# A change to a kernel

A Trainium2 kernel in raw Bass. Each change is traced through the code before it is run; then its result is given, and at the end why.

## The inputs

From the reference program:

~~~python
kernel_name = 'mk_conv_seq_d4_conv_nchw128_e1eb27'
~~~

The reference program's inputs, by name, type and shape:

~~~text
x: float32 [4, 128, 64, 64]
L0_conv_q_w: float32 [128, 128]
L0_conv_q_b: float32 [128]
L0_conv_v_w: float32 [128, 128]
L0_conv_v_b: float32 [128]
L0_conv_lw1_w: float32 [32, 128]
L0_conv_lw1_b: float32 [32]
L0_conv_lw2_w: float32 [1, 32]
L0_conv_lw2_b: float32 [1]
L0_conv_bw1_w: float32 [32, 128]
L0_conv_bw1_b: float32 [32]
L0_conv_bw2_w: float32 [1, 32]
L0_conv_bw2_b: float32 [1]
L0_conv_lin_w: float32 [128, 128, 3, 3]
L0_conv_lin_b: float32 [128]
L1_conv_W_in: float32 [128, 256]
L1_conv_K_conv: float32 [128, 1, 3, 3]
L1_conv_b_conv: float32 [128]
L1_conv_gamma: float32 [128]
L1_conv_beta: float32 [128]
L1_conv_W_dt: float32 [128, 136]
L1_conv_b_dt: float32 [136]
L1_conv_W_dtr: float32 [8, 128]
L1_conv_b_dtr: float32 [128]
L1_conv_A_log: float32 [128, 64]
L1_conv_D_param: float32 [128]
L1_conv_W_out: float32 [128, 128]
L2_conv_Wf: float32 [1, 128]
L2_conv_bf: float32 [1]
L2_conv_Wg: float32 [1, 128]
L2_conv_bg: float32 [1]
L2_conv_Wh: float32 [128, 128]
L2_conv_bh: float32 [128]
L3_conv_Win: float32 [512, 128]
L3_conv_conv_w: float32 [256, 1, 4]
L3_conv_conv_b: float32 [256]
L3_conv_Wx: float32 [40, 256]
L3_conv_Wdt: float32 [256, 8]
L3_conv_bdt: float32 [256]
L3_conv_A_log: float32 [256, 16]
L3_conv_D: float32 [256]
L3_conv_Wout: float32 [128, 256]
L3_conv_gn_w: float32 [128]
L3_conv_gn_b: float32 [128]
~~~

## The kernel

This version passes the check below. Parts that the changes do not touch are left out, as marked.

~~~python
from contextlib import ExitStack
import numpy as _np
import concourse.bass as bass
from concourse import mybir
F32 = mybir.dt.float32
BF16 = mybir.dt.bfloat16
ALU = mybir.AluOpType
ACT = mybir.ActivationFunctionType
AX = mybir.AxisListType
B, C, H, W = 4, 128, 64, 64
N = H * W
T = N // 128
BANK = 512
# ... lines 14 to 16 left out
    at, out = 0, {}
# ... lines 18 to 21 left out
MID = C // 4
# ... lines 23 to 25 left out
def sparse_attention_layer(nc, x, w, weights_in, first_in, rest_in):
    CH = 1024
# ... lines 28 to 37 left out
    with ctx:
        sb = lambda name, shape, dt=F32: ctx.enter_context(nc.sbuf_tensor("l0_" + name, shape, dt))
        sem = lambda name: ctx.enter_context(nc.semaphore("l0_" + name))
        wt = lambda name: w[:, L0_AT[name]]
        ident, ones = wt("ident"), wt("ones")
# ... lines 43 to 66 left out
        ps = ctx.enter_context(nc.psum_tensor("l0_ps", [128, 8, BANK], F32))
# ... lines 68 to 92 left out
        def _(pe):
# ... lines 94 to 99 left out
            with pe.Fori(0, B) as b:
# ... lines 101 to 126 left out
                for t in range(T):
                    p, at = t // 4 % 2, t // 8 * BANK + t % 4 * 128
                    own = slice(2 * MID * p, 2 * MID * (p + 1))
# ... lines 130 to 202 left out
        def _(act):
# ... lines 204 to 207 left out
            with act.Fori(0, B) as b:
# ... lines 209 to 220 left out
                def step(new, old, older, h):
# ... lines 222 to 231 left out
                    def copy(g):
                        act.wait_ge([even_mm, odd_mm][g % 2], (b * T + old) * (G // 2) + g // 2 + 1 + TURNED_CREDIT)
                        act.wait_ge(av_mm, (b * T + old) * G + g - 1 + AV_CREDIT)
                        nc.scalar.activation(attnT[:, g % 2, :], ps[:, 4 + g % 2, :],
                                             ACT.Copy).then_inc([even_out, odd_out][g % 2], 1)
# ... lines 237 to 242 left out
                    def out():
                        act.wait_ge(av_mm, (b * T + older) * G + G + AV_CREDIT)
                        nc.scalar.activation(y[:, ds(older * 2 + 1, 2), 1:W + 1],
                                             ps[:, 6 + h, 0:128].rearrange("p (a c) -> p a c", a=2),
                                             ACT.Copy).then_inc(o_out, 1)
# ... lines 248 to 379 left out
PARTS = 3
SEL = 32
# ... lines 382 to 386 left out
def scan_layer(nc, x, w, sel, weights_in, conv_weights):
    CH = 1024
    NC = N // CH
    NCH = B * NC
    PAIRS = S1 // 2
    BLK = CH // 128
    HS, DS, CS, XS = 4, 4, 5, 4
    ctx = ExitStack()
    with ctx:
        sb = lambda name, shape, dt=F32: ctx.enter_context(nc.sbuf_tensor("l1_" + name, shape, dt))
        sem = lambda name: ctx.enter_context(nc.semaphore("l1_" + name))
        wt = lambda name: w[:, L1_AT[name]]
        ident = wt("ident")
        half = lambda j: slice(j * BANK, (j + 1) * BANK)
# ... lines 401 to 403 left out
        hc = sb("hc", [128, CS, CH])
        decay = sb("decay", [128, DS, CH])
        xt = sb("xt", [128, XS, BANK])
        u = sb("u", [128, 2, CH])
        delta = sb("delta", [128, 2, CH])
        du = sb("du", [128, 2, CH])
        duT = sb("duT", [128, 2, BLK, 128])
# ... lines 411 to 427 left out
        ps = ctx.enter_context(nc.psum_tensor("l1_ps", [128, 8, BANK], F32))
        flat = lambda a: ps[:, a:a + 2, :].rearrange("p a b -> p (a b)")
        even_in, odd_in, y_sum = flat(0), flat(2), flat(4)
# ... lines 431 to 442 left out
        delta_ready = sem("delta_ready"); du_ready = sem("du_ready"); duT_mm = sem("duT_mm"); duT_out = sem("duT_out")
        conv_mm = sem("conv_mm"); silu_out = sem("silu_out"); g_out = sem("g_out")
        b_mm = sem("b_mm"); inp_done = sem("inp_done"); xt_ready = sem("xt_ready"); xt_mm = sem("xt_mm")
        decay_ready = sem("decay_ready"); scan_done = sem("scan_done"); kept = sem("kept")
        c_in = [sem(f"c_in_{i}") for i in range(CS)]
        hc_done = sem("hc_done"); sum_mm = sem("sum_mm"); y_out = sem("y_out"); yg_ready = sem("yg_ready")
        out_mm = sem("out_mm"); residual_done = sem("residual_done")
        def at_least(engine, signal, count):
            if count > 0:
                engine.wait_ge(signal, count)
# ... lines 453 to 458 left out
        def _(sp):
# ... lines 460 to 462 left out
            def load_row(K, q):
# ... lines 464 to 467 left out
                sp.dma_start(hc[:, unit % CS, :], rows_dram[unit:unit + 1, :].broadcast_to([128, CH]))\
                    .then_inc(c_in[unit % CS], 16)
# ... lines 470 to 477 left out
        def _(pe):
# ... lines 479 to 508 left out
            def prep_c(K, p, j):
# ... lines 510 to 513 left out
                nc.tensor.matmul(prep_ps[0:S1, :], wt("c_w"), u[:, p, half(j)], start=True, stop=True).then_inc(bc_mm, 1)
# ... lines 515 to 529 left out
            def prep_duT(K, p, j):
# ... lines 531 to 534 left out
                else:
                    pe.wait_ge(duT_out, 2 * K + 1)
# ... lines 537 to 555 left out
            def project(K, j):
# ... lines 557 to 561 left out
                elif K + 2 == NCH:
                    pe.wait_ge(duT_out, 2 * NCH)
                else:
                    pe.wait_ge(residual_done, 2 * K)
                nc.tensor.matmul(prep_ps, wt("out_w"), yg[:, half(j)], start=True, stop=True).then_inc(out_mm, 1)
            def broadcast_B(P, p):
                k = P % PAIRS
                if k == 0:
                    pe.wait_ge(stack_ready, P // PAIRS + 1)
# ... lines 571 to 583 left out
            def add_state(unit):
                K, q = divmod(unit, S1)
                if q == 0:
                    at_least(pe, y_out, K)
                pe.wait_ge(hc_done, unit + 1)
                for j in range(2):
                    ins = nc.tensor.matmul(y_sum[:, half(j)], ident, hc[:, unit % CS, half(j)], start=q == 0,
                                           stop=q == S1 - 1)
                ins.then_inc(sum_mm, 1)
# ... lines 593 to 648 left out
        def _(act):
            def u_copy(K, p, j):
# ... lines 651 to 653 left out
                nc.scalar.activation(u[:, p, half(j)], prep_ps, ACT.Identity).then_inc(u_out, 1)
            def roots(K):
# ... lines 656 to 658 left out
                nc.scalar.activation(root[:], root[:], ACT.Exp, scale=-0.5).then_inc(root_ready, 1)
# ... lines 660 to 688 left out
            def soft_exp(K, p):
# ... lines 690 to 693 left out
                nc.scalar.activation(z1[:], z1[:], ACT.Exp, scale=-1.0).then_inc(exp_ln, 1)
# ... lines 695 to 701 left out
            def duT_copy(K, p, j):
                act.wait_ge(duT_mm, 2 * K + j + 1)
                nc.scalar.activation(duT[:, p, 4 * j:4 * j + 4, :].rearrange("p t d -> p (t d)"), prep_ps,
                                     ACT.Identity).then_inc(duT_out, 1)
            def silu(K, j):
# ... lines 707 to 709 left out
                nc.scalar.activation(cg[:, half(j)], conv_ps, ACT.Silu, bias=wt("conv_b")).then_inc(silu_out, 1)
                nc.scalar.preload_act_table_set("natural_log_exp_and_others")
            def decays(unit, p):
                K, q = divmod(unit, S1)
                if q == 0:
                    act.wait_ge(delta_ready, K + 1)
                at_least(act, scan_done, unit - DS + 1)
                nc.scalar.activation(decay[:, unit % DS, :], delta[:, p, :], ACT.Exp,
                                     scale=wt("A")[:, q:q + 1]).then_inc(decay_ready, 1)
            def odd_input(P, p):
                K, k = divmod(P, PAIRS)
                if k == 0:
                    act.wait_ge(duT_out, 2 * K + 2)
                    act.wait_ge(bt_ready, K + 1)
                for hf in range(2):
                    at_least(act, xt_mm, 2 * P + hf - XS + 1)
                    for t in range(4):
                        blk = 4 * hf + t
                        ins = nc.scalar.activation(xt[:, (2 * P + hf) % XS, t * 128:(t + 1) * 128], duT[:, p, blk, :],
# ... lines 729 to 732 left out
            nc.scalar.activation(wt("A"), wt("A"), ACT.Exp).then_inc(A_ready, 1)
# ... lines 734 to 755 left out
            for K in range(NCH):
                p = K % 2
                for k in range(PAIRS):
                    P = K * PAIRS + k
                    if P + 1 < NCH * PAIRS:
                        own = p if k + 1 < PAIRS else 1 - p
                        decays(2 * P + 2, own)
                        odd_input(P + 1, own)
                        decays(2 * P + 3, own)
# ... lines 765 to 793 left out
        def _(pool):
            def squares(K, p):
                pool.wait_ge(u_out, 2 * K + 2)
                at_least(pool, delta_ready, K)
                nc.gpsimd.tensor_tensor(usq[:], u[:, p, :], u[:, p, :], ALU.mult).then_inc(squared, 1)
            def split_rest(K):
                pool.wait_ge(part_ready, 2 * K + 1)
                own = rest[0:PARTS * SEL, :]
                nc.gpsimd.tensor_tensor(own, own, part[:], ALU.subtract).then_inc(rest_ready, 1)
# ... lines 803 to 806 left out
            def soft_max(K, p):
                pool.wait_ge(exp_ln, 3 * K + 3)
                nc.gpsimd.tensor_tensor(delta[:, p, :], delta[:, p, :], z2[:], ALU.add).then_inc(low_ready, 1)
# ... lines 810 to 812 left out
            def soft_sum(K, p):
                pool.wait_ge(low_ready, 2 * K + 2)
                nc.gpsimd.tensor_tensor(delta[:, p, :], delta[:, p, :], z3[:], ALU.add).then_inc(delta_ready, 1)
            def input_rate(K, p):
                pool.wait_ge(delta_ready, K + 1)
                pool.wait_ge(u_ready, 2 * K + 2)
                nc.gpsimd.tensor_tensor(du[:, p, :], delta[:, p, :], u[:, p, :], ALU.mult).then_inc(du_ready, 1)
            def add_conv(K):
                pool.wait_ge(g_out, 2 * K + 2)
                pool.wait_ge(y_out, K + 1)
                nc.gpsimd.tensor_tensor(yg[:], yg[:], cg[:], ALU.add).then_inc(yg_ready, 1)
            def product(unit):
                pool.wait_ge(c_in[unit % CS], 16 * (unit // CS) + 16)
                pool.wait_ge(scan_done, unit + 1)
                nc.gpsimd.tensor_tensor(hc[:, unit % CS, :], h[:, unit % HS, :], hc[:, unit % CS, :],
                                        ALU.mult).then_inc(hc_done, 1)
# ... lines 829 to 835 left out
            for K in range(NCH):
                p = K % 2
                for k in range(PAIRS):
                    P = K * PAIRS + k
# ... lines 840 to 860 left out
        def _(dve):
# ... lines 862 to 873 left out
            def scale_u(K, p, j):
                dve.wait_ge(rstd_mm, 2 * K + j + 1)
                part_u = u[:, p, half(j)]
# ... lines 877 to 883 left out
            def gate_conv(K, j):
                dve.wait_ge(silu_out, 2 * K + j + 1)
                part_g = cg[:, half(j)]
                nc.vector.scalar_tensor_tensor(out=part_g, in0=conv_ps, scalar=wt("conv_b"), in1=part_g, op0=ALU.add,
                                               op1=ALU.mult).then_inc(g_out, 1)
            def add_y(K, p):
                dve.wait_ge(sum_mm, (K + 1) * S1)
                at_least(dve, out_mm, 2 * K)
                nc.vector.scalar_tensor_tensor(out=yg[:], in0=u[:, p, :], scalar=wt("D"), in1=y_sum, op0=ALU.mult,
                                               op1=ALU.add).then_inc(y_out, 1)
            def residual(K, j):
                dve.wait_ge(out_mm, 2 * K + j + 1)
                own = x[:, K * CH + j * BANK:K * CH + (j + 1) * BANK]
                nc.vector.tensor_tensor(own, own, prep_ps, ALU.add).then_inc(residual_done, 1)
            def even_input(P, p):
                if P % PAIRS == 0:
                    dve.wait_ge(du_ready, P // PAIRS + 1)
                dve.wait_ge(b_mm, P + 1)
                nc.vector.tensor_tensor(even_in, du[:, p, :], even_in, ALU.mult).then_inc(inp_done, 1)
            def scan(P, odd):
                unit = 2 * P + odd
                K, q = divmod(unit, S1)
                if odd:
# ... lines 907 to 910 left out
                dve.wait_ge(decay_ready, unit + 1)
                at_least(dve, hc_done, unit - HS + 1)
                before = carry[:, q:q + 1] if K % NC else zero[:]
                nc.vector.tensor_tensor_scan(h[:, unit % HS, :], decay[:, unit % DS, :], odd_in if odd else even_in,
# ... lines 915 to 927 left out
            nc.vector.tensor_scalar(wt("A"), wt("A"), -1.0, None, ALU.mult).then_inc(setup, 1)
# ... lines 929 to 937 left out
            for K in range(NCH):
                p = K % 2
                for k in range(PAIRS):
                    P = K * PAIRS + k
# ... lines 942 to 945 left out
                    if P + 1 < NCH * PAIRS:
                        even_input(P + 1, p if k + 1 < PAIRS else 1 - p)
# ... lines 948 to 970 left out
def rank_one_attention_layer(nc, x, w, weights_in, x_dram):
    BANK_ORDER = [*range(1, NB), 0]
    ctx = ExitStack()
    with ctx:
        sb = lambda name, shape, dt=F32: ctx.enter_context(nc.sbuf_tensor("l2_" + name, shape, dt))
        sem = lambda name: ctx.enter_context(nc.semaphore("l2_" + name))
# ... lines 977 to 991 left out
        ps = ctx.enter_context(nc.psum_tensor("l2_ps", [128, 8, BANK], F32))
# ... lines 993 to 995 left out
        exp_ready = sem("exp_ready"); hs_ready = sem("hs_ready"); tile_mm = sem("tile_mm"); sum_mm = sem("sum_mm")
# ... lines 997 to 999 left out
        def _(sp):
            for b in range(B):
                for j in range(0, NB, 2):
                    sp.wait_ge(bank_free, NB + b * NB + j + 2)
                    at = slice(b * N + j * BANK, b * N + (j + 2) * BANK)
# ... lines 1005 to 1007 left out
        def _(pe):
            pe.sem_inc(tile_mm, 2)
            pe.wait_ge(weights_in, 16)
            with pe.Fori(0, B) as b:
# ... lines 1012 to 1022 left out
                for n, j in enumerate(BANK_ORDER):
# ... lines 1024 to 1030 left out
                def tile(t, s, start=False, stop=False):
                    pe.wait_ge(hs_ready, b * T + t + 1)
                    for j in range(NB):
                        ins = nc.tensor.matmul(ps[:, j, :], hs[:, s, :], E[:, s, j * BANK:(j + 1) * BANK], start=start,
                                               stop=stop)
                        if stop:
                            ins.then_inc(sum_mm, 1)
# ... lines 1038 to 1044 left out
                pe.wait_ge(sum_mm, b * NB + NB)
                pe.sem_inc(tile_mm, 1)
        @block.scalar
        def _(act):
            act.wait_ge(weights_in, 16)
            with act.Fori(0, B) as b:
                for n, j in enumerate(BANK_ORDER):
# ... lines 1052 to 1055 left out
                with act.Fori(0, T - 1, 2) as t:
                    for s in range(2):
                        act.wait_ge(tile_mm, b * T + t + s + 1)
                        nc.scalar.activation(E[:, s, :], g[:], ACT.Exp, scale=f[:, ds(t + s, 1)],
# ... lines 1060 to 1062 left out
        def _(dve):
            dve.sem_inc(bank_free, NB)
            dve.wait_ge(weights_in, 16)
            with dve.Fori(0, B) as b:
                nc.vector.tensor_copy(xb[:], x[:, ds(b * N, N)]).then_inc(xb_ready, 1)
                for n, j in enumerate(BANK_ORDER):
# ... lines 1069 to 1085 left out
                for n, j in enumerate(BANK_ORDER):
# ... lines 1087 to 1097 left out
                for j in range(NB):
                    dve.wait_ge(sum_mm, b * NB + j + 1)
# ... lines 1100 to 1103 left out
TI = DI // 128
S3 = 16
# ... lines 1106 to 1110 left out
C_AT = ODD_AT + S3 // 2
L3_WEIGHTS = [("u_w", DI), ("z_w", DI), ("bc_w", TI * 128), ("dtr_w", DI), ("out_w", DI), ("ident", C),
              ("A", TI * S3), ("conv_b", TI), ("dtr_b", TI), ("D", TI), ("gn_w", 1), ("gn_b", 1),
              ("group_mean", C), ("below_top", 2), ("minus_one", 1)]
L3_AT, L3_WIDTH = columns(L3_WEIGHTS)
def two_way_scan_layer(nc, x_dram, w, w3, conv3, sel, weights_in, retired, out):
    L = B * N
    CH = 1024
    NCH = L // CH
    NK = 2 * NCH
    NS = NK * TI
    PAIRS = S3 // 2
    BLK = CH // 128
    HS, DS, CS, XS = 4, 4, 5, 4
    ctx = ExitStack()
    with ctx:
        sb = lambda name, shape, dt=F32: ctx.enter_context(nc.sbuf_tensor("l3_" + name, shape, dt))
        sem = lambda name: ctx.enter_context(nc.semaphore("l3_" + name))
        rows_dram = nc.dram_tensor("l3_rows_dram", [NK * S3, CH], F32, kind="Internal").ap()
# ... lines 1130 to 1132 left out
        ident = wt("ident")
        col = lambda name, i, n=1: w[:, L3_AT[name].start + i:L3_AT[name].start + i + n]
        half = lambda j: slice(j * BANK, (j + 1) * BANK)
        taps = sb("taps", [128, K3, DI])
        ring = sb("ring", [128, (HS + DS + CS) * CH])
        slots = lambda at, n: ring[:, at * CH:(at + n) * CH].rearrange("p (s n) -> p s n", s=n)
        h, decay, hc = slots(0, HS), slots(HS, DS), slots(HS + DS, CS)
        xw = sb("xw", [128, 3, CH + PAD])
        xt = sb("xt", [128, XS, BANK])
# ... lines 1142 to 1147 stand in the diff
        stack = sb("stack", [PARTS * SEL, 2, CH], BF16)
        z1, z2, z3 = (sb(f"z{i}", [128, CH]) for i in (1, 2, 3))
        yg = sb("yg", [128, 3, CH])
        rest = sb("rest", [128, CH])
        part = sb("part", [PARTS * SEL, CH], BF16)
# ... lines 1153 to 1155 left out
        carry = sb("carry", [128, TI * S3])
# ... lines 1157 to 1159 left out
        ps = ctx.enter_context(nc.psum_tensor("l3_ps", [128, 8, BANK], F32))
        flat = lambda a: ps[:, a:a + 2, :].rearrange("p a b -> p (a b)")
        even_in, odd_in, y_sum = flat(0), flat(2), flat(4)
        odd_bank = lambda hf: ps[:, 2 + hf, :]
        U, V = ps[:, 6, :], ps[:, 7, :]
# ... lines 1165 to 1168 left out
        bc_mm = sem("bc_mm"); rest_out = sem("rest_out"); part_ready = sem("part_ready"); rest_ready = sem("rest_ready")
        stack_ready = sem("stack_ready"); rows_stored = sem("rows_stored"); bt_mm = sem("bt_mm"); bt_ready = sem("bt_ready")
        delta_mm = sem("delta_mm"); delta_out = sem("delta_out"); exp_ln = sem("exp_ln")
        max_ready = sem("max_ready"); low_ready = sem("low_ready"); delta_ready = sem("delta_ready")
        du_ready = sem("du_ready"); duT_mm = sem("duT_mm"); duT_out = sem("duT_out")
# ... lines 1174 to 1179 stand in the diff
        def at_least(engine, signal, count):
            if count > 0:
                engine.wait_ge(signal, count)
        def place(K):
            d, c = divmod(K, NCH)
            return (NCH - 1 - c) * CH if d else c * CH
        forward = lambda K: K < NCH
        def keeps_before(P):
            d, i = divmod(P, NCH * TI * PAIRS)
            kept_pairs = (NCH - 1) * TI * PAIRS
# ... lines 1190 to 1194 left out
        with nc.Block() as block:
            @block.sync
            def _(sp):
# ... lines 1198 to 1206 left out
                def store_rows(K):
                    sp.wait_ge(rest_out, 2 * K + 2)
                    sp.dma_start(rows_dram[K * S3:(K + 1) * S3, :], rest[C_AT:C_AT + S3, :]).then_inc(rows_stored, 16)
                def load_c(S, q):
                    K = S // TI
                    unit = S * S3 + q
                    if q == 0 and S % TI == 0:
                        sp.wait_ge(rows_stored, 16 * K + 16)
# ... lines 1215 to 1220 stand in the diff
                    sp.dma_start(gate_dram[:, e * L + place(K):e * L + place(K) + CH], gate[:, e, :])\
                        .then_inc(gate_stored, 16)
                def load_gate(S):
                    K, e = divmod(S, TI)
                    sp.wait_ge(gated_ready, S - 1)
# ... lines 1226 to 1234 left out
                    sp.wait_ge(recon_ready, 2 * K + 2)
                    sp.dma_start(recon_dram[:, place(K):place(K) + CH], recon[:]).then_inc(recon_stored, 16)
                sp.dma_start(w, w3).then_inc(weights_in, 16)
                sp.dma_start(conv_rows, conv3).then_inc(weights_in, 16)
# ... lines 1239 to 1244 stand in the diff
                        load_c(S, q)
                        if q == 2 and e == 1 and K + 1 < NK:
                            store_rows(K + 1)
                        if q == 3 and e == 0 and K > 1:
                            store_recon(K - 2)
                        if q == 4 and e == 0 and 3 <= K + 2 < NK:
                            load_x(K + 2)
                        if q == 6 and not forward(K):
# ... lines 1253 to 1258 stand in the diff
                load_recon(NK - 1)
                store_recon(NK - 1)
                sp.wait_ge(recon_stored, 16 * NK)
            @block.tensor
            def _(pe):
                def conv(n, some):
# ... lines 1265 to 1269 left out
                    for k in some:
                        at = j * BANK + (k if forward(K) else PAD - k)
                        ins = nc.tensor.matmul([U, V][j], taps[:, k, e * 128:(e + 1) * 128], xw[:, K % 3, at:at + BANK],
# ... lines 1273 to 1275 left out
                def project_z(S, j):
                    K, e = divmod(S, TI)
                    at = PAD + j * BANK
                    nc.tensor.matmul([V, U][j], col("z_w", e * 128, 128), xw[:, K % 3, at:at + BANK], start=True,
                                     stop=True).then_inc(z_mm, 1)
                def project_bc(K, j):
                    pe.wait_ge(u_out, 4 * K + 3 + j)
                    for e in range(TI):
                        ins = nc.tensor.matmul([U, V][j], col("bc_w", e * 128, 128), u[:, K % 2, e, half(j)],
                                               start=e == 0, stop=e == TI - 1)
                    ins.then_inc(bc_mm, 1)
                def turn_B(K):
                    pe.wait_ge(rest_out, 2 * K + 2)
                    for t in range(BLK):
                        ins = nc.tensor.transpose(V[:, t * SEL:(t + 1) * SEL], rest[DT_AT:128, t * 128:(t + 1) * 128],
                                                  w[DT_AT:128, L3_AT["ident"].start + DT_AT:L3_AT["ident"].stop])
                    ins.then_inc(bt_mm, 1)
                def project_delta(T, j):
                    e = T % TI
                    nc.tensor.matmul([V, U][j], w[DT_AT:DT_AT + R3, L3_AT["dtr_w"].start + e * 128:L3_AT["dtr_w"].start + (e + 1) * 128],
                                     rest[DT_AT:DT_AT + R3, half(j)], start=True, stop=True).then_inc(delta_mm, 1)
                def turn_du(T, j):
                    pe.wait_ge(du_ready, T + 1)
                    for t in range(4):
                        at = j * BANK + t * 128
                        ins = nc.tensor.transpose([V, U][j][:, t * 128:(t + 1) * 128], du[:, T % 2, at:at + 128], ident)
                    ins.then_inc(duT_mm, 1)
                def project_out(K, j):
                    pe.wait_ge(gated_ready, 2 * K + 2)
                    for e in range(TI):
                        ins = nc.tensor.matmul([U, V][j], col("out_w", e * 128, 128), yg[:, (K * TI + e) % 3, half(j)],
                                               start=e == 0, stop=e == TI - 1)
                    ins.then_inc(out_mm, 1)
                def broadcast_B(P):
                    S, r = divmod(P, PAIRS)
# ... lines 1311 to 1314 left out
                    for j in range(2):
                        ins = nc.tensor.matmul(even_in[:, half(j)], sel[:, r * 128:(r + 1) * 128], stack[:, K % 2, half(j)],
                                               start=True, stop=True)
                    ins.then_inc(b_mm, 1)
                def turn_back(P):
                    at_least(pe, scan_done, 2 * P)
                    for hf in range(2):
                        pe.wait_ge(xt_ready, 2 * P + hf + 1)
                        for t in range(4):
# ... lines 1324 to 1338 stand in the diff
                    more = S + 1 < NS
                    if r == 0 and more:
                        pe.wait_ge(duT_out, 2 * S + 2)
                        if e == 1:
                            pe.wait_ge(rest_out, 2 * K + 4)
                        elif K > 1:
# ... lines 1345 to 1360 left out
                    if r in (3, 4) and n < 4 * NK:
                        if r == 3 and forward(K):
                            pe.wait_ge(gate_out, 2 * S + 1)
                        elif r == 3 and e == 1:
# ... lines 1365 to 1369 left out
                    if r == 5:
                        if forward(K):
                            pe.wait_ge(gate_out, 2 * S + 2)
                        elif n < 4 * NK:
                            pe.wait_ge(u_out, n + 1)
                        elif more:
                            pe.wait_ge(delta_out, 2 * S + 4)
                    if r == 6 and more:
                        if n < 4 * NK:
                            pe.wait_ge(u_out, n + 2)
                        elif e == 1:
# ... lines 1381 to 1387 left out
                    if r == 7 and more:
                        pe.wait_ge(duT_out, 2 * S + 3)
# ... lines 1390 to 1405 left out
                for n in (4, 5):
                    conv(n, range(K3))
                pe.wait_ge(u_out, 6)
                for j in range(2):
                    turn_du(0, j)
# ... lines 1411 to 1425 stand in the diff
            @block.scalar
            def _(act):
                def silu_u(n):
                    K, e, j = n // 4, n // 2 % 2, n % 2
                    act.wait_ge(u_mm, n + 1)
                    at_least(act, y_out, 2 * K + e - 3)
                    nc.scalar.activation(u[:, K % 2, e, half(j)], [U, V][j], ACT.Silu, bias=col("conv_b", e)).then_inc(u_out, 1)
                def silu_z(S, j):
# ... lines 1434 to 1437 left out
                    nc.scalar.activation(gate[:, e, half(j)], [V, U][j], ACT.Silu).then_inc(gate_out, 1)
                def exp_set():
                    nc.scalar.preload_act_table_set("natural_log_exp_and_others")
                def rest_copy(K, j):
# ... lines 1442 to 1446 left out
                    nc.scalar.activation(rest[:, half(j)], [U, V][j], ACT.Copy).then_inc(rest_out, 1)
# ... lines 1448 to 1455 left out
                def delta_copy(T, j):
                    act.wait_ge(delta_mm, 2 * T + j + 1)
                    nc.scalar.activation(delta[:, T % 2, half(j)], [V, U][j], ACT.Identity,
                                         bias=col("dtr_b", T % TI)).then_inc(delta_out, 1)
                def soft_exp(T):
                    act.wait_ge(delta_out, 2 * T + 2)
                    at_least(act, delta_ready, T)
                    nc.scalar.activation(z1[:], delta[:, T % 2, :], ACT.Abs)
                    act.drain()
                    nc.scalar.activation(z1[:], z1[:], ACT.Exp, scale=-1.0).then_inc(exp_ln, 1)
                def soft_log(T):
                    act.wait_ge(exp_ln, 3 * T + 1)
                    at_least(act, low_ready, T)
                    at_least(act, delta_ready, T)
                    nc.scalar.activation(z3[:], z1[:], ACT.Identity, bias=1.0)
                    act.drain()
                    nc.scalar.activation(z3[:], z3[:], ACT.Identity, bias=wt("minus_one")).then_inc(exp_ln, 1)
# ... lines 1473 to 1480 stand in the diff
                    nc.scalar.activation(recon[:, half(j)], [U, V][j], ACT.Copy).then_inc(recon_ready, 1)
                def decays(unit):
# ... lines 1483 to 1490 stand in the diff
                    K = S // TI
                    if r == 0:
                        act.wait_ge(duT_out, 2 * S + 2)
                        act.wait_ge(bt_ready, K + 1)
                    for hf in range(2):
                        at_least(act, xt_mm, 2 * P + hf - XS + 1)
                        for t in range(4):
                            ins = nc.scalar.activation(xt[:, (2 * P + hf) % XS, t * 128:(t + 1) * 128],
                                                       duT[:, S % 2, 4 * hf + t, :], ACT.Identity,
                                                       scale=BT[:, K % 2, 4 * hf + t, r:r + 1])
                        ins.then_inc(xt_ready, 1)
                def pieces(S, r):
                    K, e = divmod(S, TI)
                    n = 2 * S + 6
                    more = S + 1 < NS
                    if r == 0 and more:
                        for j in range(2):
                            delta_copy(S + 1, j)
                    if r == 1 and more:
                        soft_exp(S + 1)
                    if r == 1 and e == 1 and K + 1 < NK:
                        split_high(K + 1)
                    if r == 2 and more:
                        soft_log(S + 1)
                    if r == 3 and e == 1 and K + 1 < NK:
                        split_middle(K + 1)
                    if r == 2 and forward(K):
                        silu_u(n)
                        silu_z(S, 0)
                        exp_set()
                    if r == 4 and forward(K):
                        silu_u(n + 1)
                        silu_z(S, 1)
                        exp_set()
                    if r == 4 and not forward(K) and n < 4 * NK:
                        silu_u(n)
                        silu_u(n + 1)
                        exp_set()
                    if r == 6 and more:
                        for j in range(2):
                            duT_copy(S + 1, j)
                    if r in (5, 7) and e == 0 and K + 1 < NK:
                        rest_copy(K + 1, r // 7)
                    if r in (5, 7) and e == 1 and K and forward(K - 1):
                        result_copy(K - 1, r // 7)
                act.wait_ge(weights_in, 32)
                exp_set()
                nc.scalar.activation(wt("A"), wt("A"), ACT.Exp).then_inc(A_ready, 1)
# ... lines 1539 to 1558 left out
                for P in range(NS * PAIRS):
                    if P + 1 < NS * PAIRS:
# ... lines 1561 to 1563 left out
                    pieces(*divmod(P, PAIRS))
            @block.gpsimd
            def _(pool):
                def split_rest(K):
                    pool.wait_ge(part_ready, 2 * K + 1)
                    own = rest[0:PARTS * SEL, :]
                    nc.gpsimd.tensor_tensor(own, own, part[:], ALU.subtract).then_inc(rest_ready, 1)
# ... lines 1571 to 1577 left out
                def soft_sum(T):
                    pool.wait_ge(max_ready, T + 1)
                    pool.wait_ge(low_ready, T + 1)
                    nc.gpsimd.tensor_tensor(delta[:, T % 2, :], delta[:, T % 2, :], z3[:], ALU.add).then_inc(delta_ready, 1)
                def input_rate(T):
                    K, e = divmod(T, TI)
                    pool.wait_ge(delta_ready, T + 1)
                    pool.wait_ge(u_out, 4 * K + 2 * e + 2)
                    nc.gpsimd.tensor_tensor(du[:, T % 2, :], delta[:, T % 2, :], u[:, K % 2, e, :],
                                            ALU.mult).then_inc(du_ready, 1)
                def gating(S):
                    K, e = divmod(S, TI)
                    pool.wait_ge(y_out, S + 1)
# ... lines 1591 to 1595 left out
                def product(unit):
                    pool.wait_ge(c_in[unit % CS], 16 * (unit // CS) + 16)
                    pool.wait_ge(scan_done, unit + 1)
                    nc.gpsimd.tensor_tensor(hc[:, unit % CS, :], h[:, unit % HS, :], hc[:, unit % CS, :],
                                            ALU.mult).then_inc(hc_done, 1)
# ... lines 1601 to 1605 left out
                for P in range(NS * PAIRS):
                    S, r = divmod(P, PAIRS)
# ... lines 1608 to 1616 left out
                    if S + 1 < NS:
# ... lines 1618 to 1623 left out
                gating(NS - 1)
            @block.vector
            def _(dve):
                def bt_copy(K):
                    dve.wait_ge(bt_mm, K + 1)
                    turned = V[:, 0:BLK * SEL].rearrange("p (t n) -> p t n", t=BLK)
                    nc.vector.tensor_copy(BT[:, K % 2, :, :], turned[:, :, R3:R3 + S3 // 2]).then_inc(bt_ready, 1)
                def soft_max(T):
                    dve.wait_ge(exp_ln, 3 * T + 3)
                    own = delta[:, T % 2, :]
                    nc.vector.scalar_tensor_tensor(out=own, in0=own, scalar=0.0, in1=z2[:], op0=ALU.max,
                                                   op1=ALU.add).then_inc(max_ready, 1)
                def add_y(S):
                    K, e = divmod(S, TI)
                    dve.wait_ge(sum_mm, (S + 1) * S3)
                    if S >= 3:
                        dve.wait_ge(out_mm, 2 * ((S - 3) // TI) + 2)
                    nc.vector.scalar_tensor_tensor(out=yg[:, S % 3, :], in0=u[:, K % 2, e, :], scalar=col("D", e),
                                                   in1=y_sum, op0=ALU.mult, op1=ALU.add).then_inc(y_out, 1)
                def result(K, j):
# ... lines 1644 to 1646 left out
                    nc.vector.tensor_tensor(recon[:, half(j)], loaded[:, half(j)], [U, V][j], ALU.add).then_inc(recon_ready, 1)
                    dve.wait_ge(recon_ready, 2 * K + j + 1)
                    nc.vector.bn_stats(stats[:, place(K) // BANK + j, :], recon[:, half(j)])
                def even_input(P):
                    S, r = divmod(P, PAIRS)
# ... lines 1652 to 1655 left out
                def scan(P, odd):
                    unit = 2 * P + odd
                    S, q = divmod(unit, S3)
                    K, e = divmod(S, TI)
                    order = slice(None) if forward(K) else slice(None, None, -1)
                    if odd:
# ... lines 1662 to 1665 left out
                    dve.wait_ge(decay_ready, unit + 1)
                    at_least(dve, hc_done, unit - HS + 1)
                    before = carry[:, e * S3 + q:e * S3 + q + 1] if K % NCH else zero[:]
                    x_now = odd_in if odd else even_in
                    nc.vector.tensor_tensor_scan(h[:, unit % HS, order], decay[:, unit % DS, order], x_now[:, order],
                                                 before, ALU.mult, ALU.add).then_inc(scan_done, 1)
                def keep(unit):
                    S, q = divmod(unit, S3)
                    K, e = divmod(S, TI)
                    at = CH - 1 if forward(K) else 0
                    dve.wait_ge(scan_done, unit + 1)
                    nc.vector.tensor_copy(carry[:, e * S3 + q:e * S3 + q + 1], h[:, unit % HS, at:at + 1]).then_inc(kept, 1)
                def pieces(S, r):
                    K, e = divmod(S, TI)
                    if e == 1 and K + 1 < NK:
                        if r == 1:
                            bt_copy(K + 1)
                    if S + 1 < NS:
                        if r == 3:
                            soft_max(S + 1)
                    if r in (5, 7) and e == 1 and K and not forward(K - 1):
                        result(K - 1, r // 7)
                    if r == 3 and S == (NCH - 2) * TI:
                        dve.wait_ge(z_mm, 4 * (NCH - 3) + 4)
                        nc.vector.memset(xw[:, NCH % 3, CH:CH + PAD], 0.0).then_inc(pad_ready, 1)
# ... lines 1691 to 1697 left out
                nc.vector.tensor_scalar(wt("A"), wt("A"), -1.0, None, ALU.mult).then_inc(setup, 1)
# ... lines 1699 to 1701 left out
                for P in range(NS * PAIRS):
                    S, r = divmod(P, PAIRS)
# ... lines 1704 to 1707 left out
                    if P + 1 < NS * PAIRS:
# ... lines 1709 to 1712 left out
                    pieces(S, r)
                add_y(NS - 1)
# ... lines 1715 to 1725 left out
        with nc.Block() as block:
            @block.sync
            def _(sp):
                def load(i):
                    at = slice(i * FC, (i + 1) * FC)
# ... lines 1731 to 1791 left out
        sem = lambda name: ctx.enter_context(nc.semaphore(name))
# ... lines 1793 to 1818 left out
def packed(at, width, entries):
    w = _np.zeros((128, width), _np.float32)
# ... lines 1821 to 1824 left out
def column(a):
    return a[:, None]
def rows(a, n=128):
    return _np.broadcast_to(a[None, :], (n, a.shape[0]))
def layer0_arrays(q_w, q_b, v_w, v_b, lw1_w, lw1_b, lw2_w, lw2_b, bw1_w, bw1_b, bw2_w, bw2_b, lin_w, lin_b):
    return packed(L0_AT, L0_WIDTH, [
        ("q_w", 0, q_w.T), ("v_w", 0, v_w.T), ("branch_w1", 0, lw1_w.T), ("branch_w1", MID, bw1_w.T),
        ("branch_w2", 0, _np.concatenate([lw2_w.T, _np.zeros((MID, 1))] * 2)),
        ("branch_w2", 1, _np.concatenate([_np.zeros((MID, 1)), bw2_w.T] * 2)),
        ("lin_w", 0, lin_w.transpose(1, 2, 3, 0).reshape(C, 9 * C)), ("v_b", 0, rows(v_b)), ("q_b", 0, column(q_b)),
        ("branch_b1", 0, column(_np.concatenate([lw1_b, bw1_b] * 2))), ("branch_b2", 0, rows(lw2_b)),
        ("branch_b2", 1, rows(bw2_b)), ("lin_b", 0, column(lin_b)), ("ident", 0, _np.eye(128)),
        ("ones", 0, _np.ones((128, C)))])
def layer1_arrays(W_in, K_conv, b_conv, gamma, beta, W_dt, b_dt, W_dtr, b_dtr, A_log, D_param, W_out):
    by_unit = _np.arange(S1).reshape(2, S1 // 2).T.reshape(-1)
    even_B, odd_B, all_C = slice(R1, R1 + SEL), slice(R1 + SEL, R1 + S1), R1 + S1 + by_unit
    low_rank = _np.zeros((128, C), _np.float32)
    low_rank[DT_AT:DT_AT + R1] = W_dtr
    below_top = _np.zeros((128, 2), _np.float32)
    below_top[SEL:3 * SEL, 0] = 1
    below_top[2 * SEL:3 * SEL, 1] = 1
    entries = [("in_w", 0, W_in[:, :C]), ("bdt_w", DT_AT, W_dt[:, :R1]), ("c_w", 0, W_dt[:, all_C]),
               ("bt_w", 0, W_dt[:, odd_B]), ("bt_b", 0, rows(b_dt[odd_B])), ("dtr_w", 0, low_rank),
               ("out_w", 0, W_out), ("ident", 0, _np.eye(128)), ("ones", 0, _np.ones((128, 1))),
               ("A", 0, A_log[:, by_unit]), ("below_top", 0, below_top), ("minus_one", 0, _np.full((128, 1), -1)),
               ("bdt_b", 0, column(_np.concatenate([b_dt[even_B]] * PARTS + [b_dt[:R1]]))),
               ("c_b", 0, column(b_dt[all_C])), ("conv_b", 0, column(b_conv)), ("gamma", 0, column(gamma)),
               ("beta", 0, column(beta)), ("dtr_b", 0, column(b_dtr)), ("D", 0, column(D_param))]
    entries += [("bdt_w", a * SEL, W_dt[:, even_B]) for a in range(PARTS)]
    taps = rows(K_conv[:, 0].transpose(1, 2, 0).reshape(9 * C))
    return packed(L1_AT, L1_WIDTH, entries), _np.concatenate([W_in[:, C:], taps], 1)
# ... lines 1856 to 1858 left out
def layer3_arrays(Win, conv_w, conv_b, Wx, Wdt, bdt, A_log, D, Wout, gn_w, gn_b):
    by_unit = _np.arange(S3).reshape(2, S3 // 2).T.reshape(-1)
    B_rows, C_rows = Wx[R3:R3 + S3], Wx[R3 + S3:]
    entries = [("u_w", 0, Win[:DI].T), ("z_w", 0, Win[DI:].T), ("gn_w", 0, column(gn_w)),
               ("gn_b", 0, column(gn_b)), ("ident", 0, _np.eye(128))]
    for e in range(TI):
        own = slice(e * 128, (e + 1) * 128)
        for a in range(PARTS):
# ... lines 1867 to 1873 stand in the diff
        group_mean[first:first + GROUP, first:first + GROUP] = 1 / GROUP
    below_top = _np.zeros((128, 2), _np.float32)
    below_top[SEL:3 * SEL, 0] = 1
    below_top[2 * SEL:3 * SEL, 1] = 1
    low_rank = _np.zeros((128, DI), _np.float32)
    low_rank[DT_AT:DT_AT + R3] = Wdt.T
    entries += [("dtr_w", 0, low_rank), ("group_mean", 0, group_mean), ("below_top", 0, below_top),
                ("minus_one", 0, _np.full((128, 1), -1))]
    return packed(L3_AT, L3_WIDTH, entries), rows(conv_w[:, 0].T.reshape(K3 * DI))
def one_hot_rows():
    select = _np.zeros((PARTS * SEL, SEL, 128), _np.float32)
# ... lines 1885 to 1888 left out
def kernel(**inputs):
    import concourse.bacc as _bacc
    from concourse.bass_utils import run_bass_kernel_spmd as _run
    own = lambda layer: {k[len(layer) + 1:]: _np.asarray(v) for k, v in inputs.items() if k.startswith(layer)}
    w1, conv1 = layer1_arrays(**own("L1_conv"))
    w3, conv3 = layer3_arrays(**own("L3_conv"))
    arrays = {"x_in": _np.asarray(inputs["x"]), "w0": layer0_arrays(**own("L0_conv")), "w1": w1, "conv1": conv1,
              "w2": layer2_arrays(**own("L2_conv")), "w3": w3, "conv3": conv3, "one_hots": one_hot_rows()}
    arrays = {name: _np.ascontiguousarray(a) for name, a in arrays.items()}
# ... lines 1898 to 1904 left out
~~~

## The check

Each version is built for the chip and then run in the instruction-level simulator with its race detector on. The run must end, and the outputs must be finite and agree with the reference within bounds. A version can fail by a data race, a semaphore race, a deadlock, NaN or inf, wrong values, a read of memory that it has not written, or a refusal by the build. The simulator fills memory that was never written with NaN and refuses most reads of bytes that still belong to an earlier tile.

## Change 1, to the kernel above

~~~diff
--- before.py
+++ after.py
@@ -1142,6 +1142,7 @@
         u = sb("u", [128, 2, TI, CH])
         gate = sb("gate", [128, TI, CH])
         delta = sb("delta", [128, 2, CH])
+        crossed = sb("crossed", [128, 2, CH])
         du = sb("du", [128, 2, CH])
         duT = sb("duT", [128, 2, BLK, 128])
         BT = sb("BT", [128, 2, BLK, S3 // 2])
@@ -1174,6 +1175,8 @@
         b_mm = sem("b_mm"); inp_done = sem("inp_done"); xt_ready = sem("xt_ready"); xt_mm = sem("xt_mm")
         decay_ready = sem("decay_ready"); scan_done = sem("scan_done"); kept = sem("kept")
         c_in = [sem(f"c_in_{i}") for i in range(CS)]
+        first_half_mm = sem("first_half_mm")
+        crossed_in = [sem(f"crossed_in_{i}") for i in range(2)]
         hc_done = sem("hc_done"); sum_mm = sem("sum_mm"); y_out = sem("y_out"); gated_ready = sem("gated_ready")
         out_mm = sem("out_mm"); recon_ready = sem("recon_ready"); recon_stored = sem("recon_stored")
         recon_loaded = sem("recon_loaded")
@@ -1215,6 +1218,12 @@
                     at_least(sp, sum_mm, unit - CS + 1)
                     sp.dma_start(hc[:, unit % CS, :], rows_dram[K * S3 + q:K * S3 + q + 1, :].broadcast_to([128, CH]))\
                         .then_inc(c_in[unit % CS], 16)
+                def cross_delta(T):
+                    sp.wait_ge(delta_ready, T + 1)
+                    at_least(sp, decay_ready, S3 * (T - 1))
+                    for side in range(2):
+                        sp.dma_start(crossed[64 * side:64 * side + 64, T % 2, :],
+                                     delta[64 - 64 * side:128 - 64 * side, T % 2, :]).then_inc(crossed_in[T % 2], 16)
                 def store_gate(S):
                     K, e = divmod(S, TI)
                     sp.wait_ge(gate_out, 2 * S + 2)
@@ -1239,6 +1248,7 @@
                 for K in range(3):
                     load_x(K)
                 store_rows(0)
+                cross_delta(0)
                 for S in range(NS):
                     K, e = divmod(S, TI)
                     for q in range(S3):
@@ -1253,6 +1263,8 @@
                             load_gate(S)
                         if q == 8 and e == 0 and K and not forward(K - 1):
                             load_recon(K - 1)
+                        if q == 11 and S + 1 < NS:
+                            cross_delta(S + 1)
                         if q == 12 and forward(K):
                             store_gate(S)
                 store_recon(NK - 2)
@@ -1324,15 +1336,21 @@
                             ins = nc.tensor.transpose(odd_bank(hf)[:, t * 128:(t + 1) * 128],
                                                       xt[:, (2 * P + hf) % XS, t * 128:(t + 1) * 128], ident)
                         ins.then_inc(xt_mm, 1)
-                def add_state(unit):
-                    S, q = divmod(unit, S3)
-                    if q == 0:
-                        at_least(pe, y_out, S)
-                    pe.wait_ge(hc_done, unit + 1)
-                    for j in range(2):
-                        ins = nc.tensor.matmul(y_sum[:, half(j)], ident, hc[:, unit % CS, half(j)], start=q == 0,
-                                               stop=q == S3 - 1)
-                    ins.then_inc(sum_mm, 1)
+                def add_pair(P, phase):
+                    S, r = divmod(P, PAIRS)
+                    if phase == 0:
+                        if r == 0:
+                            at_least(pe, y_out, S)
+                        pe.wait_ge(hc_done, 2 * P + 2)
+                    lower, upper = slice(0, 64), slice(64, 128)
+                    for own, other, j in ((lower, upper, phase), (upper, lower, 1 - phase)):
+                        for odd, to in enumerate((own, other)):
+                            ins = nc.tensor.matmul(ps[to, 4 + j, :], ident[own, own], hc[own, (2 * P + odd) % CS, half(j)],
+                                                   start=r == 0 and phase == 0, stop=r == PAIRS - 1 and phase == 1)
+                    if phase == 1:
+                        ins.then_inc(sum_mm, 2)
+                    elif P >= NS * PAIRS - 2:
+                        ins.then_inc(first_half_mm, 1)
                 def pieces(S, r):
                     K, e = divmod(S, TI)
                     n = 2 * S + 6
@@ -1411,15 +1429,18 @@
                 broadcast_B(0)
                 for P in range(NS * PAIRS):
                     turn_back(P)
+                    pieces(*divmod(P, PAIRS))
                     if P:
-                        add_state(2 * P - 2)
-                    pieces(*divmod(P, PAIRS))
+                        add_pair(P - 1, 0)
                     if P + 1 < NS * PAIRS:
                         broadcast_B(P + 1)
+                    else:
+                        pe.wait_ge(first_half_mm, 1)
                     if P:
-                        add_state(2 * P - 1)
-                for unit in range(2 * NS * PAIRS - 2, 2 * NS * PAIRS):
-                    add_state(unit)
+                        add_pair(P - 1, 1)
+                add_pair(NS * PAIRS - 1, 0)
+                pe.wait_ge(first_half_mm, 2)
+                add_pair(NS * PAIRS - 1, 1)
                 pe.wait_ge(recon_ready, 2 * NK - 2)
                 for j in range(2):
                     project_out(NK - 1, j)
@@ -1473,8 +1494,8 @@
                     nc.scalar.activation(z2[:], z1[:], ACT.Ln, bias=1.0).then_inc(exp_ln, 1)
                 def duT_copy(T, j):
                     act.wait_ge(duT_mm, 2 * T + j + 1)
-                    nc.scalar.activation(duT[:, T % 2, 4 * j:4 * j + 4, :].rearrange("p t d -> p (t d)"), [V, U][j],
-                                         ACT.Copy).then_inc(duT_out, 1)
+                    nc.scalar.activation(duT[:, T % 2, 4 * j:4 * j + 4, :].rearrange("p t (s d) -> p t s d", s=2)[:, :, ::-1, :],
+                                         [V, U][j].rearrange("p (t s d) -> p t s d", t=4, s=2), ACT.Copy).then_inc(duT_out, 1)
                 def result_copy(K, j):
                     act.wait_ge(out_mm, 2 * K + j + 1)
                     at_least(act, recon_stored, 16 * K)
@@ -1483,8 +1504,10 @@
                     S, q = divmod(unit, S3)
                     if q == 0:
                         act.wait_ge(delta_ready, S + 1)
+                    if q == 1:
+                        act.wait_ge(crossed_in[S % 2], 32 * (S // 2) + 32)
                     at_least(act, scan_done, unit - DS + 1)
-                    nc.scalar.activation(decay[:, unit % DS, :], delta[:, S % 2, :], ACT.Exp,
+                    nc.scalar.activation(decay[:, unit % DS, :], (crossed if q % 2 else delta)[:, S % 2, :], ACT.Exp,
                                          scale=col("A", S % TI * S3 + q)).then_inc(decay_ready, 1)
                 def odd_input(P):
                     S, r = divmod(P, PAIRS)
@@ -1867,7 +1890,8 @@
             entries.append(("bc_w", e * 128 + a * SEL, B_rows[:S3 // 2, own].T))
         entries += [("bc_w", e * 128 + DT_AT, Wx[:R3, own].T), ("bc_w", e * 128 + ODD_AT, B_rows[S3 // 2:, own].T),
                     ("bc_w", e * 128 + C_AT, C_rows[by_unit][:, own].T), ("out_w", e * 128, Wout[:, own].T),
-                    ("A", e * S3, A_log[own][:, by_unit]), ("conv_b", e, column(conv_b[own])),
+                    ("A", e * S3, _np.where(_np.arange(S3) % 2, _np.roll(A_log[own][:, by_unit], 64, 0), A_log[own][:, by_unit])),
+                    ("conv_b", e, column(conv_b[own])),
                     ("dtr_b", e, column(bdt[own])), ("D", e, column(D[own]))]
     group_mean = _np.zeros((C, C), _np.float32)
     for first in range(0, C, GROUP):
~~~

### Trace

1. Hunks in order.
 - New SBUF `crossed` [128, 2, CH], 8 KiB per partition.
 - New semaphores `first_half_mm` and `crossed_in[0..1]`.
 - `cross_delta(T)` on SP: two DMAs swap the partition halves of `delta[:, T % 2]` into `crossed[:, T % 2]`.
 - It is called for T=0 before the loop, and for S+1 after `load_c(S, 11)`.
 - `add_state` becomes `add_pair(P, phase)`: 64-row, 64-column matmuls into PSUM banks 4 and 5, with `sum_mm` +2.
 - The PE loop runs `pieces` before the adds and gains `first_half_mm` waits.
 - `duT_copy` swaps the 64-column halves of each block.
 - `decays` reads `crossed` for odd q and waits on `crossed_in` at q == 1.
 - The host rolls the odd columns of `A` by 64 partitions.

2. Space. Visible layer 3 tensors: ring 52 KiB, u 16, xw about 12, z 12, yg 12, and gate, delta, du, duT, xt at 8 each, plus smaller ones and weights. The total cannot be formed because several allocations are left out. The visible ones leave room for 8 KiB, so the sum is skipped.

3. Is the odd layout consistent? Even q keeps channel p on partition p. Odd q must hold channel p xor 64.
 - Decay: `crossed[0:64] <- delta[64:128]` and `crossed[64:128] <- delta[0:64]`. The `A` column for odd q is rolled by 64 on axis 0 of 128 rows, which is the same swap. The device's exp and -1 are elementwise.
 - Input: `duT` is time by channel. The write `[:, :, ::-1, :]` puts channels 0..63 at columns 64..127. `xt` scales per time partition, and `turn_back` transposes it, so bank rows are swapped channels.
 - Only `odd_input` reads `duT` in the printed code; `even_input` uses `du` unswapped.
 - Carry is a column per q, written and read in the same layout. C rows are broadcast to all partitions, so `product` is indifferent.
 All three factors agree.

4. Is the ACT operand legal? Output dims are 128, 4, 2, 64 with steps row, 128, -64, 1. Input is the same shape with +64. The partition is dim 0, there are three free dims, and the dtype is fp32. A negative step is already used by the scan's `order`. Both sides hold 512 elements.

5. `add_pair` sums, phase 0.
 - Lower rows, j=0: even unit to ps[0:64, 4], odd unit to ps[64:128, 4].
 - Upper rows, j=1: even to ps[64:128, 5], odd to ps[0:64, 5].
 Phase 1.
 - Lower rows, j=1: even to ps[0:64, 5], odd to ps[64:128, 5].
 - Upper rows, j=0: even to ps[64:128, 4], odd to ps[0:64, 4].
 Thus ps[0:64, 4] gets lower even plus upper odd, which are channels 0..63 of half 0. The other three regions also get one even and one odd term. `ident[own, own]` is a 64×64 identity in both cases, with matching row starts.

6. Can one `start` erase another? Phase 0 at r == 0 starts each of four bank × half regions once. By the Trainium skill's PSUM page, the zero region is the bank times the quadrants written, so 0..63 and 64..127 are independent. Phase 1 has no start and adds to all four with bits set. `stop` at r=7, phase 1 also covers all four.

7. Row-tile collision. That page says two different row tiles may not access one bank together. Inside a phase, the lower row tile uses one bank and the upper the other. Between phases of one pair, bank 4 changes row tile.
 - Middle trip: two 96-row `broadcast_B` matmuls stand between phases, overlapping both row tiles. Eight 128-row transposes of `turn_back` stand between phase 1 and the next phase 0.
 - Let L = NS*PAIRS-1. At P=L there is no broadcast, and `pe.wait_ge(first_half_mm, 1)` waits for pair L-1 phase 0. Pair L waits for 2. The increments come from P = L-1 and L only, so the counts fit.
 - Phase 1 of L-1, then phase 0 of L: upper rows into bank 4, then lower rows into bank 4, with only `hc_done >= 2L+2` between them. Does that imply phase 1 has completed? The load of unit 2L+1 needs `sum_mm >= 2L-3`, met by pair L-2. No chain reaches phase 1 of L-1.
 - In time, phase 0 of L-1 waits for `hc_done` 2L. Pool then needs products 2L and 2L+1 at [128,1024]; half the skill's 4497 ns for N=2048 gives about 2.2 µs each. That serial pair leaves room for the short tiled matmuls unless PE arrives late. This is a gap in strict ordering, not a certain overlap.

8. `sum_mm` by twos. `load_c` for unit 2P waits for 2P-4, exact. For 2P+1 it waits for 2P-3, now met at 2P-2, by phase 1 of P-2 at the end of PE iteration P-1. Neither slot is freed early. That phase needs `hc_done` 2P-2 and `broadcast_B(P)`, not unit 2P+1, so no cycle. `add_y` waits for 16(S+1), reached at the same place in the PE loop as before.

9. Earlier wait on `hc_done`. Phase 0 for P-1 needs 2P before `broadcast_B(P+1)`. Product 2P-1 needs `scan_done` 2P, which `turn_back(P)` already awaited, and its C row, released by step 8. The Pool order is left out. At P=1, hc rows 0..4 load with no `sum_mm` wait, so the first trip runs. `at_least(pe, y_out, S)` still precedes the starting writes.

10. `pieces` before the adds. Its printed waits are on `duT_out`, `rest_out`, `u_out`, `gate_out`, `delta_out`, `du_ready` and `gated_ready`. None needs the moved add: y of S completes at the end of iteration 8(S+1), as before.

11. `cross_delta` reuse. Slot T%2 was last read by decays of T-2; `decay_ready >= 16(T-1)` covers all of them. T=1 skips because slot 1 is new; T=2 waits for 16. Source: `delta_ready >= T+1`. The next writer of that delta slot, `delta_copy(T+2)`, runs on ACT after ACT's q == 1 wait for `crossed_in`, so the DMA reads are complete.

12. `crossed_in` counts. Each T adds 2×16. T=0 needs 32, T=2 needs 64, T=3 needs 64 on the other semaphore. T+2 cannot issue before ACT passed T's wait, by the `decay_ready` gate. Full totals are awaited, as the DMA page requires.

13. Can SP stall into a cycle? After row 11 of S it waits for `delta_ready` S+2, from `soft_max` at r == 3 and `soft_sum`. Rows up to 11 serve pairs through r=5. PE needs `du_ready` for T=S+1 before ACT's `duT_copy` at r == 6, so `soft_sum` must come about then or earlier. Its exact Pool line is left out. Nothing printed closes a cycle. `cross_delta(0)` needs only preparation whose loads are already issued.

14. Weighing. Layout, accumulation, slot reuse and counts close. The riskiest new access is the row-tile swap on banks 4 and 5, closed between phases by `broadcast_B` or `first_half_mm`. The tail handover from L-1 to L rests on `hc_done` timing and is the main remaining danger, as a possible bank conflict. The forecast is a pass, with moderate confidence.

Verdict before the run: it passes the check (chance of passing: 66 in 100).

### Result

The version failed with a data race.

~~~text
PsumBankConflict: PSUM bank conflict (core 0): PE WRITE(l3_ps) and the earlier PE WRITE(l3_ps) both use PSUM bank 5, partitions 0-31, and nothing orders them: the earlier instruction is PE instruction #19722 and engine PE is only synchronized with PE instructions through #19708. PSUM collision: two Tensor Engine matmuls from different row tiles (stationary operands at SBUF partitions 64 and 0, tiling mode 64x64) write the same PSUM bank quadrant (partitions 0-63 and 0-63) without ordering. The PE array runs different row tiles of one tiling mode concurrently; on trn2 this is NRT error 1004 (PSUM_COLLISION) at 4 or more fp32 columns per matmul and silently wrong sums at 1-2 columns.
Prior Instruction I-38240 :  PE Matmult out=[dt.float32@l3_ps_set+2560:[[4096, 64], [1, 512]]] in=[dt.float32@l3_ring_set+861696:[[13312, 64], [1, 512]], dt.float32@w3_sb_set+102400:[[1579, 64], [1, 64]]] start_tensor_calc=True stop_tensor_calc=False tile_size=(64, 64) tile_position=(64, 0) 
Current Instruction I-38244 :  PE Matmult out=[dt.float32@l3_ps_set+2560:[[4096, 64], [1, 512]]] in=[dt.float32@l3_ring_set+8704:[[13312, 64], [1, 512]], dt.float32@w3_sb_set+1280:[[1579, 64], [1, 64]]] start_tensor_calc=False stop_tensor_calc=False tile_size=(64, 64) tile_position=(0, 0) 
~~~

## Trying a fix

Both matmuls write `ps[0:64, 5]`. Offset 2560 is bank 5. The earlier one reads upper rows of `hc` slot 1 at half 1 with start True: phase 0, odd unit, r == 0. The current one reads lower rows of slot 0 at half 1: phase 1, even unit. PE is synchronized only through #19708, before #19722. Only `broadcast_B` stands there, so step 7 is wrong that it closes the middle trips: it waits for no increment of phase 0. `add_pair` set this off; `first_half_mm` guards only the tail. The repair here is to wait on completion at every change of row tile on banks 4 and 5. Phase 1 of one pair and phase 0 of the next swap row tiles on banks 4 and 5 too, so waits inside `add_pair` cover both handovers.

~~~diff
--- before.py
+++ after.py
@@ -1342,5 +1342,8 @@
                         if r == 0:
                             at_least(pe, y_out, S)
+                        at_least(pe, sum_mm, 2 * P)
                         pe.wait_ge(hc_done, 2 * P + 2)
+                    else:
+                        pe.wait_ge(first_half_mm, P + 1)
                     lower, upper = slice(0, 64), slice(64, 128)
                     for own, other, j in ((lower, upper, phase), (upper, lower, 1 - phase)):
@@ -1350,5 +1353,5 @@
                     if phase == 1:
                         ins.then_inc(sum_mm, 2)
-                    elif P >= NS * PAIRS - 2:
+                    else:
                         ins.then_inc(first_half_mm, 1)
                 def pieces(S, r):
@@ -1435,10 +1438,7 @@
                     if P + 1 < NS * PAIRS:
                         broadcast_B(P + 1)
-                    else:
-                        pe.wait_ge(first_half_mm, 1)
                     if P:
                         add_pair(P - 1, 1)
                 add_pair(NS * PAIRS - 1, 0)
-                pe.wait_ge(first_half_mm, 2)
                 add_pair(NS * PAIRS - 1, 1)
                 pe.wait_ge(recon_ready, 2 * NK - 2)
~~~

Phase 0 of pair P raises `first_half_mm` to P + 1, and phase 1 waits for it. Phase 1 raises `sum_mm` to 2P + 2, and phase 0 of the next pair waits for that. Each awaited increment is earlier in PE order, so no cycle arises, and no space is added. The counts end at 512 and 1024. What remains is a second fault hidden so far, most likely in the crossed layout or SP order; both traced clean. Chance of passing: 84 in 100.

The patched version passed the check.

The run confirms that the patched version passes the check; it was not run on a chip. The waits cure the fault and give up overlap at each change of row tile on banks 4 and 5. At r == 0 the `sum_mm` wait adds nothing to `y_out`. No run tested the `sum_mm` wait alone. The cause says step 7 "closes the middle trips"; that word is step 14's. The counts 512 and 1024 take `TI` as 2, inferred because `DI` is left out.

## Why change 1 failed

The rule that decides the case is on the Trainium skill's PSUM page: different row tiles may not access one PSUM bank at the same time, and software has to synchronise them. Matmuls complete in program order, so a wait for the increment on the last matmul of a phase covers the whole phase.

The old `add_state` used all 128 rows, hence one row tile, and needed no such wait. Whether the two 96-row broadcasts already separate these writes on a chip is not run.

The trace in hindsight. Step 7 found the exact hazard, then let it pass for the middle trips: "two 96-row `broadcast_B` matmuls stand between phases, overlapping both row tiles." It took intervening matmuls for synchronisation. The printed branch `elif P >= NS * PAIRS - 2` showed that ordinary phase 0 matmuls increment nothing. A wait for a later PE increment, such as the `b_mm` of the broadcast between the phases, would have covered them, but no such wait stands before phase 1; the message reports PE synchronised only through an instruction before phase 0's last matmul.

The same step treated the eight `turn_back` transposes as an order for the reverse handover. It set the tail from L-1 to L aside with a time estimate, although it had found no chain. Step 14 then called the swap "closed between phases by `broadcast_B` or `first_half_mm`".

The patched version does not have the tail gap: `at_least(pe, sum_mm, 2 * P)` waits for phase 1 of the previous pair. Whether the check would stop a version at that handover alone is not run.

To carry over. When a matmul is split into row tiles of one tiling mode that take turns on a PSUM bank quadrant, find for each such change of row tile an explicit PE drain before the later tile's first write, or a semaphore incremented by the earlier tile's last matmul, or by a later matmul, and awaited before the later tile's first write, directly or through a chain of waits on other engines. Other matmuls issued between them, or an estimate of elapsed time, are no such wait or drain.
